# A change to a kernel

A Trainium2 kernel in raw Bass. Each change is traced through the code before it is run; then its result is given, and at the end why.

## The inputs

From the reference program:

~~~python
kernel_name = 'mk_macaron_d1_jaxref_r8_44e826'
~~~

The reference program's inputs, by name, type and shape:

~~~text
L0_attn_x: float32 [1, 2048, 128]
L0_attn_Wq: float32 [128, 128]
L0_attn_bq: float32 [128]
L0_attn_Wk: float32 [128, 128]
L0_attn_bk: float32 [128]
L0_attn_Wv: float32 [128, 128]
L0_attn_bv: float32 [128]
L0_attn_Wo: float32 [128, 128]
L0_attn_bo: float32 [128]
L0_ffn_ln1_w: float32 [128]
L0_ffn_ln2_w: float32 [128]
L0_ffn_wq: float32 [128, 128]
L0_ffn_wk: float32 [128, 64]
L0_ffn_wv: float32 [128, 64]
L0_ffn_wo: float32 [128, 128]
L0_ffn_router_w: float32 [128, 8]
L0_ffn_w_gate: float32 [8, 128, 448]
L0_ffn_w_up: float32 [8, 128, 448]
L0_ffn_w_down: float32 [8, 448, 128]
~~~

## The kernel

This version passes the check below. Parts that the changes do not touch are left out, as marked.

~~~python
import numpy as np
import concourse.bass as bass
from concourse import mybir
F32 = mybir.dt.float32
BF16 = mybir.dt.bfloat16
I32 = mybir.dt.int32
F16 = mybir.dt.float16
ALU = mybir.AluOpType
ACT = mybir.ActivationFunctionType
AX = mybir.AxisListType
T, D = 2048, 128
TT = T // 128
# ... lines 13 to 20 left out
E, M = 8, 448
MC, MR = 4, 112
NLAYER = 3
SCALE = float(1.0 / np.sqrt(np.float32(HD)))
MASKED = -1e30
ONES = float(np.array([0x3F803F80], np.uint32).view(np.float32)[0])
# ... lines 27 to 31 left out
NSLOT = (TOPK * T + E * 127) // 128
# ... lines 33 to 38 left out
def core_schedule():
# ... lines 40 to 57 left out
    operands = [0.0, 0.0] + [float("inf")] * (NG - 2)
# ... lines 59 to 113 left out
        if s < len(steps):
            g, c = chunks[j]
            while j not in ready:
                fill(j, j)
            n = CH - max(0, kt - TPC * c) * 128
            for h in range(HPG):
                u = HPG * s + h
                main(max(exp_at.get(u - SB, 0.0) + hop, ready[j]), n / 2.4 + 3, j)
                act = max(act, pe + hop, values_at.get(s - 2, 0.0) + hop) + 52 + n * 0.83
                exp_at[u] = act
                events.append(("scores", s, j, kt, h))
            if s and g and (c, kt) == (1, 0):
                events.append(("reload", g - 1))
                if g + 1 < NG:
                    operands[g + 1] = pe + 25000
        if s:
            pj, pk = steps[s - 1]
            n = CH - max(0, pk - TPC * chunks[pj][1]) * 128
            masking = 900 if pk >= TPC * chunks[pj][1] else 0
            main(max(exp_at[HPG * s - 1] + hop + masking, sums_copied if pk == 0 else 0.0), 4 * n / 2.4 + 200,
                 min(j, len(chunks) - 1))
            values_at[s - 1] = pe
            events.append(("values", s - 1, pj, pk))
            if pj != j:
                events.append(("evacuate", pj))
                act = max(act, pe + hop) + 600
                sums_copied = act + hop
                late.append(("normalise", pj, act + hop))
    while late:
        run_late(turn % MB)
        turn += 1
    return chunks, events, pe
def macaron_kernel(nc, x_in, w5, b4, vecs, wo_w, rope, router, w_gate, w_up, w_down, out):
    def sb(name, shape, dt=F32):
        return nc.alloc_sbuf_tensor(name, shape, dt)
    xs = sb("xs", [128, TT, D])
    x1 = sb("x1", [128, TT, D])
    hT = sb("hT", [128, T])
    qa = sb("qa", [128, 2, HPG, T], BF16)
    ka = sb("ka", [128, 2, HPG, T], BF16)
    vv = sb("vv", [128, TT, H, HD + 1])
    probs = sb("probs", [128, 2, HPG, CH])
    rtab = probs[:, :, :, :].rearrange("p a h t -> p a (h t)")
    onat = sb("onat", [128, TT, D])
    arena = sb("arena", [128, 11 * CH])
    hn = onat
    def tmp(n):
        return arena[:, n * CH:(n + 1) * CH]
    otf = sb("otf", [128, 2, CH])
    rec = sb("rec", [128, 2, CH])
    w5s = otf[:, :, :].rearrange("p a t -> p (a t)")[:, 0:5 * D].rearrange("p (w d) -> p w d", w=5)
    b4s = sb("b4s", [128, 7])
    vbc = sb("vbc", [128, 2, D])
    wos = sb("wos", [128, D + 1])
    rts = sb("rts", [128, E])
    wgu = sb("wgu", [128, E, 2 * M])
    wds = sb("wds", [128, E, MC, D])
    h2 = arena[:, 0:T].rearrange("p (t d) -> p t d", d=D)
    moves = arena[:, T:T + NK * NSLOT // 2].bitcast(F16).rearrange("p (k u) -> p k u", k=NK)
    xr0 = T + NK * NSLOT // 2
    xring = arena[:, xr0:xr0 + XR * (D + TOPK)].rearrange("p (b c) -> p b c", b=XR)
    places = rtab[:, 0, :].bitcast(F16).rearrange("p (k c) -> p k c", k=NK)
    xt = hT[:, 0:2 * 128].rearrange("p (b t) -> p b t", b=2)
    obuf = hT[:, 256:256 + OR * D].rearrange("p (b d) -> p b d", b=OR)
    number = sb("number", [128, TOPK, TT])
# ... lines 179 to 184 stand in the diff
    posb = sb("posb", [128, 2, NK], I32)
    slot_f = sb("slot_f", [128, 4, NSLOT])
    to_row = sb("to_row", [128, NSLOT], I32)
    from_row = sb("from_row", [128, NSLOT], I32)
    below = sb("below", [128, 128])
    ones = sb("ones", [128, 128])
    kstep = sb("kstep", [128, TT])
    jstep = sb("jstep", [128, NSLOT])
    before = sb("before", [128, E, E])
    inti = sb("inti", [128, NSLOT + TT + NK + 128], I32)
    rw = sb("rw", [128, NSLOT * E])
    cnt = sb("cnt", [128, 4, E])
    posf = sb("posf", [128, TOPK, TT])
    posi = sb("posi", [128, TOPK, TT], I32)
    etf = sb("etf", [128, NSLOT])
    eti = sb("eti", [128, NSLOT], I32)
    identf = sb("identf", [128, 128])
    identb = sb("identb", [128, 128], BF16)
    mask_rows = sb("mask_rows", [128, 128], BF16)
    revi = sb("revi", [128, E], mybir.dt.int32)
    rev = sb("rev", [128, E])
    stats = sb("stats", [128, TT, 6])
    mv = sb("mv", [128, TT, 2])
    rst = sb("rst", [128, 4, TT])
    mpart = sb("mpart", [128, MD, HPG, TPC, NC])
    mx = sb("mx", [128, MD, 16])
    m3 = arena[0:16, CH:CH + MD * 3 * 64].bitcast(BF16).rearrange("p (j l t) -> p j l t", j=MD, l=3)
    mr = arena[0:16, 0:128]
    rden = sb("rden", [128, TPC, HPG, 1])
    gw = rec[:, :, :].rearrange("p a (b t e) -> p (a b) t e", t=TT, e=E)
    gs = sb("gs", [128, 6, TT])
    ps = nc.alloc_psum_tensor("ps", [128, 8, CH], F32)
    pflat = probs[:, :, :, :].rearrange("p a h t -> p (a h t)")
    sgb = [pflat[0:MR, i * CH:(i + 1) * CH] for i in (0, 1)]
    atb = [pflat[0:MR, i * CH:(i + 1) * CH] for i in (2, 3)]
    wcur = pflat[:, 4 * CH:4 * CH + 4 * M].rearrange("p (b m) -> p b m", b=2)
    qsplit = nc.dram_tensor("qsplit", [3, 128, T], BF16, kind="Internal").ap()
    ksplit = nc.dram_tensor("ksplit", [5, 128, T], BF16, kind="Internal").ap()
    guard = nc.dram_tensor("guard", [MD, 3, 16, 128], BF16, kind="Internal").ap()
    tokens = nc.dram_tensor("tokens", [T, D + TOPK], F32, kind="Internal").ap()
    results = nc.dram_tensor("results", [TOPK * T, D], F32, kind="Internal").ap()
    weights_loaded = nc.alloc_semaphore("weights_loaded")
    sems = []
    def sem(name):
        s = nc.alloc_semaphore(name)
        sems.append(s)
        return s
    x_loaded = sem("x_loaded")
    const_ready = sem("const_ready")
    dve_s = sem("dve_s")
    pool_s = sem("pool_s")
    variance_ready = sem("variance_ready")
    table_loaded = [sem(f"table_loaded{c}") for c in range(NC)]
    x1_ready = sem("x1_ready")
    stats_ready = sem("stats_ready")
    roots_ready = sem("roots_ready")
    normed = sem("normed")
    tokens_turned = sem("tokens_turned")
    tokens_copied = sem("tokens_copied")
    projected = sem("projected")
    terms_ready = sem("terms_ready")
    rotated = sem("rotated")
    part0_ready = sem("part0_ready")
    remainder_ready = sem("remainder_ready")
    part1_ready = sem("part1_ready")
    part2_ready = sem("part2_ready")
    values_projected = sem("values_projected")
    values_ready = sem("values_ready")
    parts_stored = [sem(f"parts_stored{k}") for k in range(PB)]
    vectors_loaded = sem("vectors_loaded")
    wo_loaded = sem("wo_loaded")
    next_loaded = sem("next_loaded")
    guard_zeroed = sem("guard_zeroed")
    chunk_loaded = [sem(f"chunk_loaded{c}") for c in range(NC)]
    group_loaded = [sem(f"group_loaded{g}") for g in range(NG)]
    scores_ready = sem("scores_ready")
    probs_ready = sem("probs_ready")
    masked = sem("masked")
    values_weighted = sem("values_weighted")
    filler_ready = sem("filler_ready")
    filler_used = sem("filler_used")
    maxima_ready = sem("maxima_ready")
    guard_split = sem("guard_split")
    guard_ready = [sem(f"guard_ready{k}") for k in range(MD)]
    guard_stored = [sem(f"guard_stored{k}") for k in range(MD)]
    output_copied = sem("output_copied")
    output_normalised = sem("output_normalised")
    dve_core_s = sem("dve_core_s")
    dve_router_s = sem("dve_router_s")
    residual_added = sem("residual_added")
    squares_ready = sem("squares_ready")
    squares_done = sem("squares_done")
    root_ready = sem("root_ready")
    h2_ready = sem("h2_ready")
    h2_turned = sem("h2_turned")
    h2_copied = sem("h2_copied")
    logits_ready = sem("logits_ready")
    gap_ready = sem("gap_ready")
# ... lines 283 to 288 stand in the diff
    places_ready = sem("places_ready")
    slots_ready = sem("slots_ready")
    tokens_stored = sem("tokens_stored")
    tile_turned = sem("tile_turned")
    tile_copied = sem("tile_copied")
    expert_copied = sem("expert_copied")
    gate_up_ready = sem("gate_up_ready")
    silu_ready = sem("silu_ready")
    act_ready = sem("act_ready")
    down_ready = sem("down_ready")
    out_copied = sem("out_copied")
    tile_loaded = [sem(f"tile_loaded{k}") for k in range(XR)]
    results_stored = [sem(f"results_stored{k}") for k in range(OR)]
    results_loaded = [sem(f"results_loaded{c}") for c in range(NC)]
    seconds_loaded = [sem(f"seconds_loaded{c}") for c in range(NC)]
    halved = sem("halved")
    output_stored = sem("output_stored")
    sum_ready = sem("sum_ready")
    swdge_sems = range(tile_loaded[0].num, results_stored[-1].num + 1)
    all_sems = range(min(s.num for s in sems), max(s.num for s in sems) + 1)
    assert len(all_sems) == len(sems)
    chunks, events, _ = core_schedule()
    def group_end(g):
        return HPG * sum(TPC * (c + 1) for gg, c in chunks if gg <= g)
    pbuf = [arena[:, 8 * CH:11 * CH][:, k * 3 * CH // 2:(k + 1) * 3 * CH // 2] for k in (0, 1)]
    pbuf.append(rec[:, :, :].rearrange("p a t -> p (a t)")[:, 0:3 * CH // 2])
    spare = x1[:, :, :].rearrange("p t d -> p (t d)")
    pbuf += [spare[:, 0:3 * CH // 2], spare[:, 3 * CH // 2:3 * CH]]
    def terms(i):
        return tmp(2 * (i % 4)), tmp(2 * (i % 4) + 1)
    def parts(i):
        return pbuf[i % PB].bitcast(BF16).rearrange("p (l t) -> p l t", l=3)
    def stored(i):
        return sum(32 if k % 2 else 16 for k in range(i % PB, i + 1, PB))
    def masks_to(j, kt):
        return TPC * j + kt - TPC * chunks[j][1] + 1
    def load_operands(sp, g, cols, done):
        b, heads, rows = g % 2, slice(g * HPG, (g + 1) * HPG), 3 * HD
        for r in range(3):
            for src, at, dst in ((qsplit, 0, qa), (ksplit, r * HD, ka)):
                sp.dma_start(dst[r * rows:(r + 1) * rows, b, :, cols],
                             src.rearrange("l (i h) t -> (l i) h t", h=H)[at:at + rows, heads, cols]
                             ).then_inc(done, 16)
    def guard_rows(b):
        return qa[64:96, b, :, :].rearrange("p h t -> p (h t)").bitcast(F32)
    def key_guard(b):
        return ka[64:96, b, :, :].rearrange("p h t -> p (h t)").bitcast(F32)
    with nc.Block() as block:
        @block.sync
        def _(sp):
            for c in range(NC):
                rows = slice(TPC * c, TPC * (c + 1))
                sp.dma_start(xs[:, rows, :], x_in[c * CH:(c + 1) * CH, :].rearrange("(t p) d -> p t d", p=128)
                             ).then_inc(chunk_loaded[c], 16)
            sp.dma_start(b4s[:, :], b4[NLAYER - 1]).then_inc(next_loaded, 16)
            sp.dma_start(w5s[:, :, :], w5[NLAYER - 1]).then_inc(next_loaded, 16)
            sp.wait_ge(next_loaded, 32)
        @block.gpsimd
        def _(pool):
            pool.memset(key_guard(1), ONES).then_inc(pool_s, 1)
            pool.wait_ge(pool_s, 1)
            n = 1
            for tile, value in ((identf, 0.0), (identb, 0.0), (mask_rows, 0.0)):
                pool.memset(tile[:, :], value).then_inc(pool_s, 1)
                n += 1
            pool.iota(revi[:, :], pattern=[[-1, E]], base=E, channel_multiplier=0).then_inc(pool_s, 1)
# ... lines 355 to 361 left out
            pool.memset(ones[:, :], 1.0).then_inc(pool_s, 1)
# ... lines 363 to 369 left out
            pool.affine_select(out=before[:, :, :], in_=before[:, :, :], compare_op=ALU.is_ge, fill=1.0,
                               base=0, pattern=[[-1, E], [1, E]], channel_multiplier=0).then_inc(const_ready, 1)
# ... lines 372 to 382 left out
        @block.vector
# ... lines 384 to 395 left out
    with nc.Fori(0, NLAYER) as layer:
        with nc.Block() as block:
            @block.sync
# ... lines 399 to 456 left out
            @block.vector
            def _(dve):
# ... lines 459 to 463 left out
                dve.tensor_scalar(rst[:, 0, :], mv[:, :, 1], LN_EPS, None, ALU.add)
                dve.tensor_scalar(rst[:, 1, :], mv[:, :, 1], b4s[:, C_MUL:C_MUL + 1], b4s[:, C_ADD:C_ADD + 1],
                                  ALU.mult, ALU.add).then_inc(variance_ready, 1)
# ... lines 467 to 478 left out
                for i in range(2 * NC):
# ... lines 480 to 484 left out
                    for k in (0, 1):
                        dve.wait_ge(projected, 2 * i + k + 1)
                        dve.scalar_tensor_tensor(terms(i)[k], ps[:, 2 + 2 * which + k, :],
                                                 b4s[:, 2 * which + k:2 * which + k + 1], rtab[:, k, c * CH:(c + 1) * CH],
                                                 ALU.add, ALU.mult).then_inc(terms_ready, 1)
# ... lines 490 to 501 left out
                for ev in events:
# ... lines 503 to 542 left out
                    elif kind == "turn":
                        c = ev[1]
                        dve.tensor_scalar(hT[:, c * CH:(c + 1) * CH], ps[:, bank, :], wos[:, D:D + 1], None,
                                          ALU.add).then_inc(filler_used, 1)
                    elif kind == "project":
# ... lines 548 to 550 left out
                        dve.tensor_tensor(y, ps[:, bank, :].rearrange("p (t d) -> p t d", d=D),
                                          vbc[:, V_BO:V_BO + 1, :].broadcast_to([128, TPC, D]),
                                          ALU.add).then_inc(filler_used, 1)
# ... lines 554 to 556 left out
                        with dve.If(layer == 1):
                            dve.tensor_tensor(xs[:, rows, :], xs[:, rows, :], y, ALU.add).then_inc(residual_added, 1)
# ... lines 559 to 564 left out
                        with dve.If(layer != 1):
                            dve.tensor_tensor(x1[:, rows, :], x1[:, rows, :], y, ALU.add).then_inc(residual_added, 1)
                            dve.wait_ge(residual_added, c + 1)
                            for k in range(TPC):
                                t = TPC * c + k
                                dve.tensor_tensor_reduce(rec[:, 1, k * D:(k + 1) * D], x1[:, t, :], x1[:, t, :],
                                                         1.0, 0.0, ALU.mult, ALU.add, rst[:, 2, t:t + 1]
                                                         ).then_inc(squares_done, 1)
                        dve.wait_ge(squares_done, TPC * (c + 1))
            @block.gpsimd
            def _(pool):
# ... lines 576 to 581 left out
                for i in range(2 * NC):
                    rotation, other = terms(i)
                    pool.wait_ge(terms_ready, 2 * i + 2)
                    pool.tensor_tensor(rotation, rotation, other, ALU.add).then_inc(rotated, 1)
# ... lines 586 to 610 left out
            @block.scalar
# ... lines 612 to 655 left out
            @block.tensor
# ... lines 657 to 766 left out
        with nc.Block() as block:
            @block.tensor
            def _(pe):
                with pe.If(layer != 1):
                    def logits(c):
                        pe.wait_ge(h2_copied, c + 1)
                        for t in range(TPC * c, TPC * (c + 1)):
                            ins = pe.matmul(ps[:, 6, t * E:(t + 1) * E], hT[:, t * 128:(t + 1) * 128], rts[:, :],
# ... lines 775 to 790 left out
                    pe.matmul(ps[:, 7, 0:TT * E], below[:, :], taken, start=True, stop=True)
                    pe.matmul(ps[:, 7, TT * E:2 * TT * E], ones[:, :], taken, start=True, stop=True).then_inc(ranks_ready, 1)
# ... lines 793 to 799 left out
            @block.scalar
# ... lines 801 to 803 left out
                    act.activation(rst[:, 2, :], rst[:, 2, :], ACT.Sqrt).then_inc(root_ready, 1)
                    for c in range(NC):
                        act.wait_ge(h2_turned, c + 1)
                        act.activation(hT[:, c * CH:(c + 1) * CH], ps[:, 4 + c % 2, :], ACT.Copy).then_inc(h2_copied, 1)
                    act.wait_ge(gap_ready, 1)
                    act.activation(gs[:, 0, :], gs[:, 5, :], ACT.Exp).then_inc(gap_exp, 1)
            @block.vector
            def _(dve):
                with dve.If(layer != 1):
                    n = [0]
                    def link(ins):
                        n[0] += 1
                        ins.then_inc(dve_router_s, 1)
                        dve.wait_ge(dve_router_s, n[0])
                    dve.tensor_scalar(rst[:, 2, :], rst[:, 2, :], 1.0 / D, RMS_EPS, ALU.mult, ALU.add).then_inc(squares_ready, 1)
                    dve.wait_ge(root_ready, 1)
                    link(dve.reciprocal(rst[:, 3, :], rst[:, 2, :]))
                    for t in range(TT):
                        dve.scalar_tensor_tensor(h2[:, t, :], x1[:, t, :], rst[:, 3, t:t + 1], vbc[:, V_LN2, :],
                                                 ALU.mult, ALU.mult).then_inc(h2_ready, 1)
                    dve.wait_ge(logits_ready, NC)
                    lg = ps[:, 6, 0:TT * E].rearrange("p (t e) -> p t e", e=E)
                    shape = [128, TT, E]
                    def wide(k):
                        return gs[:, k, :].rearrange("p (t o) -> p t o", o=1).broadcast_to(shape)
                    revb = rev[:, :].rearrange("p (o e) -> p o e", o=1).broadcast_to(shape)
                    def pick(src, dst, peak, at):
                        link(dve.tensor_reduce(gs[:, peak, :], src, axis=AX.X, op=ALU.max))
                        link(dve.tensor_tensor(gw[:, 7, :, :], src, wide(peak), ALU.is_equal))
                        link(dve.tensor_tensor(gw[:, 7, :, :], gw[:, 7, :, :], revb, ALU.mult))
                        link(dve.tensor_reduce(gs[:, at, :], gw[:, 7, :, :], axis=AX.X, op=ALU.max))
                        link(dve.tensor_tensor(dst, revb, wide(at), ALU.is_equal))
                    pick(lg, gw[:, 2, :, :], 2, 3)
                    link(dve.scalar_tensor_tensor(gw[:, 3, :, :], gw[:, 2, :, :], MASKED, lg, ALU.mult, ALU.add))
                    pick(gw[:, 3, :, :], gw[:, 4, :, :], 4, 3)
                    dve.tensor_tensor(gw[:, 5, :, :], gw[:, 2, :, :], gw[:, 4, :, :], ALU.add).then_inc(taken_ready, 1)
                    dve.tensor_tensor(gs[:, 5, :], gs[:, 4, :], gs[:, 2, :], ALU.subtract).then_inc(gap_ready, 1)
                    dve.wait_ge(gap_exp, 1)
                    link(dve.tensor_scalar(gs[:, 1, :], gs[:, 0, :], 1.0, None, ALU.add))
                    link(dve.reciprocal(gs[:, 2, :], gs[:, 1, :]))
                    dve.tensor_scalar(top_w[:, :, 0], gs[:, 2, :], 0.5, None, ALU.mult)
                    dve.scalar_tensor_tensor(top_w[:, :, 1], gs[:, 2, :], 0.5, gs[:, 0, :], ALU.mult, ALU.mult).then_inc(weights_ready, 1)
                    dve.wait_ge(ranks_ready, 1)
                    tot = gw[:, 0, :, :]
                    link(dve.tensor_copy(tot, ps[:, 7, TT * E:2 * TT * E].rearrange("p (t e) -> p t e", e=E)))
                    a, b = tot, 3
                    step = 1
                    while step < TT:
                        dst = gw[:, b, :, :]
                        dve.tensor_copy(dst[:, 0:step, :], a[:, 0:step, :])
                        link(dve.tensor_tensor(dst[:, step:TT, :], a[:, step:TT, :], a[:, 0:TT - step, :], ALU.add))
                        a, b = dst, 10 - b
                        step *= 2
                    total = a[:, TT - 1:TT, :]
                    link(dve.tensor_tensor(gw[:, 6, :, :], a, tot, ALU.subtract))
                    over = rw[:, 0:E * TT].rearrange("p (e k) -> p e k", e=E)
                    link(dve.tensor_tensor(over, total.rearrange("p o e -> p e o").broadcast_to([128, E, TT]),
                                           kstep[:, :].rearrange("p (o k) -> p o k", o=1).broadcast_to([128, E, TT]),
                                           ALU.is_gt))
                    link(dve.tensor_reduce(cnt[:, 0, :], over, axis=AX.X, op=ALU.add))
                    tri = rw[:, 0:E * E].rearrange("p (e f) -> p e f", e=E)
                    link(dve.tensor_tensor(tri, cnt[:, 0:1, :].broadcast_to([128, E, E]), before[:, :, :], ALU.mult))
                    link(dve.tensor_reduce(cnt[:, 1, :], tri, axis=AX.X, op=ALU.add))
                    link(dve.tensor_tensor(cnt[:, 2, :], cnt[:, 0, :], cnt[:, 1, :], ALU.add))
                    past = rw[:, 0:NSLOT * E].rearrange("p (j e) -> p j e", e=E)
# ... lines 869 to 875 stand in the diff
                                           ps[:, 7, 0:TT * E].rearrange("p (t e) -> p t e", e=E), ALU.add))
                    link(dve.tensor_tensor(gw[:, 3, :, :], gw[:, 6, :, :], gw[:, 2, :, :], ALU.mult))
                    link(dve.tensor_tensor(gw[:, 7, :, :], gw[:, 6, :, :], gw[:, 4, :, :], ALU.mult))
                    dve.tensor_reduce(posf[:, 0, :], gw[:, 3, :, :], axis=AX.X, op=ALU.add)
                    link(dve.tensor_reduce(posf[:, 1, :], gw[:, 7, :, :], axis=AX.X, op=ALU.add))
                    link(dve.tensor_copy(posi[:, :, :], posf[:, :, :]))
                    at = posi[:, :, :].rearrange("p k t -> p (k t)")
                    dve.tensor_scalar(posb[:, 0, :], at, 7, None, ALU.arith_shift_right)
                    link(dve.tensor_scalar(posb[:, 1, :], at, 127, None, ALU.bitwise_and))
                    link(dve.tensor_copy(posr[:, :, :], posb[:, :, :]))
                    def each(a, n):
                        return a.rearrange("p (k o) -> p k o", o=1).broadcast_to([128, NK, n])
                    def place(q):
                        ks = slice(8 * q, 8 * q + 8)
                        dve.tensor_tensor(places[:, ks, :],
                                          posr[:, 1, ks].rearrange("p (k o) -> p k o", o=1).broadcast_to([128, 8, 128]),
                                          column[:, :].rearrange("p (o c) -> p o c", o=1).broadcast_to([128, 8, 128]),
                                          ALU.is_equal).then_inc(places_ready, 1)
                    hit = onat[:, :, :].rearrange("p t d -> p (t d)")[:, 0:NK * NSLOT].rearrange("p (k u) -> p k u", k=NK)
                    link(dve.tensor_tensor(hit, each(posr[:, 0, :], NSLOT),
                                           jstep[:, :].rearrange("p (o u) -> p o u", o=1).broadcast_to([128, NK, NSLOT]),
                                           ALU.is_equal))
                    place(0)
                    dve.tensor_tensor(moves, hit, each(number[:, :, :].rearrange("p k t -> p (k t)"), NSLOT),
                                      ALU.mult).then_inc(moves_ready, 1)
                    for q in range(1, NK // 8):
                        place(q)
                    dve.wait_ge(slots_ready, 1)
# ... lines 904 to 917 stand in the diff
                    sp.wait_ge(h2_ready, TT)
                    rows = tokens.rearrange("(t p) d -> p t d", p=128)
                    sp.dma_start(rows[:, :, 0:D], h2).then_inc(tokens_stored, 16)
# ... lines 921 to 927 stand in the diff
                    def gather(u):
                        if u >= XR:
                            pool.wait_ge(tile_turned, u - XR + 1)
                            pool.wait_ge(weight_found, u - XR + 1)
# ... lines 932 to 939 stand in the diff
                        pool.wait_ge(out_copied, u + 1)
                        pool.indirect_dma_start(results, bass.IndirectOffsetOnAxis(ap=to_row[:, u:u + 1], axis=0),
                                                obuf[:, u % OR, :], None, bounds_check=TOPK * T - 1,
                                                oob_is_err=False).then_inc(results_stored[u % OR], 16)
                    for k in range(XR):
                        pool.wait_ge(tile_loaded[k], 16 * len(range(k, NSLOT, XR)))
                    for k in range(OR):
                        pool.wait_ge(results_stored[k], 16 * len(range(k, NSLOT, OR)))
                    pool.wait_ge(halved, NC)
                    for c in range(NC):
                        rows = slice(TPC * c, TPC * (c + 1))
                        pool.wait_ge(results_loaded[c], 16)
                        pool.tensor_tensor(x1[:, rows, :], x1[:, rows, :],
                                           arena[:, c * CH:(c + 1) * CH].rearrange("p (t d) -> p t d", d=D),
                                           ALU.add).then_inc(sum_ready, 1)
                    pool.dma_reset(swdge_sems)
            @block.sync
            def _(sp):
                with sp.If(layer != 1):
                    for k in range(OR):
                        sp.wait_ge(results_stored[k], 16 * len(range(k, NSLOT, OR)))
                    for c in range(NC):
                        rows = slice(c * CH, (c + 1) * CH)
                        sp.dma_start(arena[:, rows].rearrange("p (t d) -> p t d", d=D),
                                     results[rows, :].rearrange("(t p) d -> p t d", p=128)
                                     ).then_inc(results_loaded[c], 16)
                with sp.If(layer == NLAYER - 1):
                    for c in range(NC):
                        sp.wait_ge(residual_added, NC + c + 1)
                        sp.dma_start(out[c * CH:(c + 1) * CH, :].rearrange("(t p) d -> p t d", p=128),
                                     xs[:, TPC * c:TPC * (c + 1), :]).then_inc(output_stored, 16)
                    sp.wait_ge(output_stored, 16 * NC)
            @block.tensor
            def _(pe):
                def turn(u):
                    pe.wait_ge(tile_loaded[u % XR], 16 * (u // XR + 1))
                    if u:
# ... lines 977 to 982 stand in the diff
                        if 1 <= i and i + 1 < NSLOT:
                            turn(i + 1)
                        if i < NSLOT:
                            experts.append(pe.value_load(eti[0:1, i:i + 1], min_val=0, max_val=E - 1))
                            pe.wait_ge(expert_copied, i + 1)
                            pe.wait_ge(tile_copied, i + 1)
                            if i >= 2:
                                pe.wait_ge(act_ready, i - 1)
                            for b in (0, 1):
                                for k in range(MC):
                                    ins = pe.matmul(ps[0:MR, 2 * (i % 2) + b, k * 128:(k + 1) * 128],
                                                    wcur[:, i % 2, b * M + k * MR:b * M + (k + 1) * MR],
                                                    xt[:, i % 2, :], start=True, stop=True)
                                ins.then_inc(gate_up_ready, 1)
                        if i == 0:
                            turn(1)
                        if i >= 1:
                            u = i - 1
                            pe.wait_ge(act_ready, u + 1)
                            if u >= 2:
                                pe.wait_ge(out_copied, u - 1)
                            for k in range(MC):
                                ins = pe.matmul(ps[:, 4 + u % 2, 0:D], atb[u % 2][:, k * 128:(k + 1) * 128],
                                                wds[0:MR, bass.ds(experts[u], 1), k, :].rearrange("p o d -> p (o d)"),
                                                start=k == 0, stop=k == MC - 1)
                            ins.then_inc(down_ready, 1)
            @block.scalar
            def _(act):
                def copy_turned(u):
                    act.wait_ge(tile_turned, u + 1)
                    if u >= 2:
                        act.wait_ge(gate_up_ready, 2 * (u - 1))
                    act.activation(xt[:, u % 2, :], ps[:, 7, 0:128], ACT.Copy).then_inc(tile_copied, 1)
                with act.If(layer != 1):
                    def copy_expert(u):
                        expert = act.value_load(eti[0:1, u:u + 1], min_val=0, max_val=E - 1)
                        if u >= 2:
                            act.wait_ge(gate_up_ready, 2 * (u - 1))
# ... lines 1021 to 1036 stand in the diff
                        rows = slice(T + c * CH, T + (c + 1) * CH)
                        act.dma_start(arena[:, rows].rearrange("p (t d) -> p t d", d=D),
                                      results[rows, :].rearrange("(t p) d -> p t d", p=128)
                                      ).then_inc(seconds_loaded[c], 16)
            @block.vector
            def _(dve):
                with dve.If(layer != 1):
                    for c in range(NC):
                        rows = slice(TPC * c, TPC * (c + 1))
                        dve.scalar_tensor_tensor(x1[:, rows, :], x1[:, rows, :], 0.5, xs[:, rows, :],
                                                 ALU.mult, ALU.add).then_inc(halved, 1)
                    def weight(u):
                        dve.wait_ge(tile_loaded[u % XR], 16 * (u // XR + 1))
                        if u:
                            dve.wait_ge(weight_found, u)
# ... lines 1052 to 1057 stand in the diff
                            dve.wait_ge(silu_ready, i + 1)
                            dve.wait_ge(gate_up_ready, 2 * i + 2)
                            if i >= 2:
                                dve.wait_ge(down_ready, i - 1)
                            dve.tensor_tensor(atb[i % 2], sgb[i % 2], ps[0:MR, 2 * (i % 2) + 1, :],
                                              ALU.mult).then_inc(act_ready, 1)
                            if i + 1 < NSLOT:
                                weight(i + 1)
                        if i >= 1:
                            u = i - 1
                            dve.wait_ge(weight_found, u + 1)
                            dve.wait_ge(down_ready, u + 1)
                            if u >= OR:
                                dve.wait_ge(results_stored[u % OR], 16 * (u // OR))
                            dve.tensor_scalar(obuf[:, u % OR, :], ps[:, 4 + u % 2, 0:D], slot_w[:, u % XR:u % XR + 1], None,
                                              ALU.mult).then_inc(out_copied, 1)
                    for c in range(NC):
                        rows = slice(TPC * c, TPC * (c + 1))
                        dve.wait_ge(seconds_loaded[c], 16)
                        dve.wait_ge(sum_ready, c + 1)
                        dve.tensor_tensor(xs[:, rows, :], x1[:, rows, :],
                                          arena[:, T + c * CH:T + (c + 1) * CH].rearrange("p (t d) -> p t d", d=D),
                                          ALU.add).then_inc(residual_added, 1)
                        dve.wait_ge(residual_added, NC + c + 1)
                        for t in range(TPC * c, TPC * (c + 1)):
                            dve.bn_stats(stats[:, t, :], xs[:, t, :]).then_inc(stats_ready, 1)
                        dve.wait_ge(stats_ready, TPC * (c + 1))
                        for t in range(TPC * c, TPC * (c + 1)):
                            dve.bn_aggr(mv[:, t, :], stats[:, t, :]).then_inc(squares_done, 1)
                    dve.wait_ge(squares_done, 2 * TT)
        nc.all_engine_barrier(sems_to_clear=all_sems)
def rotary_tables():
    i = np.arange(HD // 2, dtype=np.float32)
    pos = np.arange(T, dtype=np.float32)
    ffn = pos[:, None] * (np.float32(1.0) / np.float32(10000.0) ** (2 * i / np.float32(HD)))[None, :]
    att = pos[:, None] * (np.float32(10000.0) ** (np.float32(-2.0) * i / np.float32(HD)))[None, :]
    tabs = []
    for angle, sign in ((ffn, -1.0), (att, 1.0), (ffn, -1.0)):
        angle = angle.astype(np.float32)
        cos, sin = np.cos(angle), np.sin(angle)
        c8 = np.concatenate([cos, cos], 1).T
        s8 = np.concatenate([np.float32(sign) * sin, sin], 1).T
        tabs.append(np.stack([np.repeat(c8, H, 0), np.repeat(s8, H, 0)], 1))
    return np.ascontiguousarray(np.stack(tabs).astype(np.float32))
def kernel(**inputs):
    import concourse.bacc as bacc
    from concourse.bass_utils import run_bass_kernel_spmd as run
    v = {k: np.asarray(a) for k, a in inputs.items()}
    f = "L0_ffn_"
    a = "L0_attn_"
    other_half = np.arange(H * HD).reshape(H, 2, HD // 2)[:, ::-1, :].reshape(-1)
    rep = H // (v[f + "wk"].shape[1] // HD)
    def heads(w):
        return np.repeat(w.reshape(D, -1, HD), rep, axis=1).reshape(D, H * HD)
    fq, fk, fv = v[f + "wq"], heads(v[f + "wk"]), heads(v[f + "wv"])
    ffn5 = np.stack([fq, fq[:, other_half], fk, fk[:, other_half], fv], 1)
    aq, ak, av = v[a + "Wq"].T, v[a + "Wk"].T, v[a + "Wv"].T
    att5 = np.stack([aq, aq, ak, ak, av], 1)
    zero, one = np.zeros(D, np.float32), np.ones(D, np.float32)
    b_ffn = np.stack([zero] * 4, 1)
    b_att = np.stack([v[a + "bq"], v[a + "bq"], v[a + "bk"], v[a + "bk"]], 1)
    c_ffn = np.stack([v[f + "ln1_w"], one * np.float32(1.0 + RMS_EPS), one * np.float32(RMS_EPS * LN_EPS)], 1)
    c_att = np.stack([one, one, one * np.float32(LN_EPS)], 1)
    v_ffn = np.concatenate([zero, v[f + "ln2_w"]])
    v_att = np.concatenate([v[a + "bo"], one])
# ... lines 1123 to 1147 left out
~~~

## The check

Each version is built for the chip and then run in the instruction-level simulator with its race detector on. The run must end, and the outputs must be finite and agree with the reference within bounds. A version can fail by a data race, a semaphore race, a deadlock, NaN or inf, wrong values, a read of memory that it has not written, or a refusal by the build. The simulator fills memory that was never written with NaN and refuses most reads of bytes that still belong to an earlier tile.

## Change 1, to the kernel above

~~~diff
--- before.py
+++ after.py
@@ -179,6 +179,7 @@
     column = sb("column", [128, 128])
     top_w = sb("top_w", [128, TT, TOPK])
     choice = sb("choice", [128, NSLOT, TOPK])
+    table = sb("table", [128, 1])
     slot_w = sb("slot_w", [128, XR + 1])
     product = sb("product", [128, TOPK])
     posr = sb("posr", [128, 2, NK])
@@ -283,6 +284,9 @@
     gap_exp = sem("gap_exp")
     weights_ready = sem("weights_ready")
     weight_found = sem("weight_found")
+    rows_found = sem("rows_found")
+    targets_found = sem("targets_found")
+    experts_found = sem("experts_found")
     taken_ready = sem("taken_ready")
     ranks_ready = sem("ranks_ready")
     moves_ready = sem("moves_ready")
@@ -869,7 +873,7 @@
                     link(dve.tensor_tensor(past, jstep[:, :].rearrange("p (j o) -> p j o", o=1).broadcast_to([128, NSLOT, E]),
                                            cnt[:, 2:3, :].broadcast_to([128, NSLOT, E]), ALU.is_ge))
                     link(dve.tensor_reduce(etf[:, :], past, axis=AX.X, op=ALU.add))
-                    dve.tensor_scalar(eti[:, :], etf[:, :], float(E - 1), None, ALU.min)
+                    dve.tensor_scalar(eti[:, :], etf[:, :], float(E - 1), None, ALU.min).then_inc(experts_found, 1)
                     link(dve.tensor_scalar(cnt[:, 3, :], cnt[:, 1, :], 128.0, None, ALU.mult))
                     link(dve.tensor_tensor(gw[:, 6, :, :], gw[:, 6, :, :], cnt[:, 3:4, :].broadcast_to([128, TT, E]), ALU.add))
                     link(dve.tensor_tensor(gw[:, 6, :, :], gw[:, 6, :, :],
@@ -904,14 +908,14 @@
                     found = ps[:, 4, 0:NSLOT]
                     link(dve.tensor_copy(slot_f[:, 0, :], found))
                     link(dve.scalar_tensor_tensor(slot_f[:, 1, :], slot_f[:, 0, :], -1.0, slot_f[:, 0, :], ALU.mult, ALU.max))
-                    dve.tensor_scalar(from_row[:, :], slot_f[:, 1, :], -1.0, 0.0, ALU.add, ALU.max)
+                    dve.tensor_scalar(from_row[:, :], slot_f[:, 1, :], -1.0, 0.0, ALU.add, ALU.max).then_inc(rows_found, 1)
                     dve.tensor_scalar(choice[:, :, 0], slot_f[:, 0, :], 0.0, None, ALU.is_gt)
                     dve.tensor_scalar(choice[:, :, 1], slot_f[:, 0, :], 0.0, None, ALU.is_lt)
                     dve.tensor_scalar(slot_f[:, 2, :], slot_f[:, 0, :], 0.0, float(T), ALU.is_lt, ALU.mult)
                     link(dve.tensor_scalar(slot_f[:, 3, :], slot_f[:, 0, :], 0.0, float(TOPK * T + 1), ALU.is_equal, ALU.mult))
                     link(dve.tensor_tensor(slot_f[:, 2, :], slot_f[:, 2, :], slot_f[:, 1, :], ALU.add))
                     link(dve.scalar_tensor_tensor(slot_f[:, 1, :], slot_f[:, 2, :], -1.0, slot_f[:, 3, :], ALU.add, ALU.add))
-                    dve.tensor_scalar(to_row[:, :], slot_f[:, 1, :], 0.0, None, ALU.max)
+                    dve.tensor_scalar(to_row[:, :], slot_f[:, 1, :], 0.0, None, ALU.max).then_inc(targets_found, 1)
             @block.sync
             def _(sp):
                 with sp.If(layer != 1):
@@ -921,7 +925,6 @@
                     sp.wait_ge(weights_ready, 1)
                     sp.dma_start(rows[:, :, D:D + TOPK], top_w[:, :, :]).then_inc(tokens_stored, 16)
                     sp.wait_ge(tokens_stored, 32)
-        with nc.Block() as block:
             @block.gpsimd
             def _(pool):
                 with pool.If(layer != 1):
@@ -932,8 +935,11 @@
                         pool.indirect_dma_start(xring[:, u % XR, :], None, tokens,
                                                 bass.IndirectOffsetOnAxis(ap=from_row[:, u:u + 1], axis=0)
                                                 ).then_inc(tile_loaded[u % XR], 16)
+                    pool.wait_ge(tokens_stored, 32)
+                    pool.wait_ge(rows_found, 1)
                     for u in range(XR - 2):
                         gather(u)
+                    pool.wait_ge(targets_found, 1)
                     for u in range(NSLOT):
                         if u + XR - 2 < NSLOT:
                             gather(u + XR - 2)
@@ -977,6 +983,7 @@
                         pe.wait_ge(tile_copied, u)
                     pe.transpose(ps[:, 7, 0:128], xring[:, u % XR, 0:D], identf[:, :]).then_inc(tile_turned, 1)
                 with pe.If(layer != 1):
+                    pe.wait_ge(experts_found, 1)
                     turn(0)
                     experts = []
                     for i in range(NSLOT + 1):
@@ -1021,16 +1028,21 @@
                         act.activation(wcur[:, u % 2, :], wgu[:, bass.ds(expert, 1), :].rearrange("p o m -> p (o m)"),
                                        ACT.Copy).then_inc(expert_copied, 1)
                     act.wait_ge(weights_loaded, 64)
+                    act.wait_ge(experts_found, 1)
                     copy_expert(0)
+                    copy_expert(1)
+                    act.activation(table[:, :], ones[:, 0:1], ACT.Silu)
                     copy_turned(0)
                     for i in range(NSLOT):
-                        if i + 1 < NSLOT:
+                        if 1 <= i and i + 1 < NSLOT:
                             copy_turned(i + 1)
                             copy_expert(i + 1)
                         act.wait_ge(gate_up_ready, 2 * i + 1)
                         if i >= 2:
                             act.wait_ge(act_ready, i - 1)
                         act.activation(sgb[i % 2], ps[0:MR, 2 * (i % 2), :], ACT.Silu).then_inc(silu_ready, 1)
+                        if i == 0:
+                            copy_turned(1)
                     for k in range(OR):
                         act.wait_ge(results_stored[k], 16 * len(range(k, NSLOT, OR)))
                     for c in range(NC):
@@ -1052,6 +1064,7 @@
                         dve.tensor_tensor_reduce(product[:, :], xring[:, u % XR, D:D + TOPK], choice[:, u, :],
                                                  1.0, 0.0, ALU.mult, ALU.add, slot_w[:, u % XR:u % XR + 1]
                                                  ).then_inc(weight_found, 1)
+                    dve.wait_ge(targets_found, 1)
                     weight(0)
                     for i in range(NSLOT + 1):
                         if i < NSLOT:
~~~

### Trace

1. The hunks, in order.
 - `table = sb("table", [128, 1])`: a new F32 tile, 4 bytes per partition.
 - `rows_found`, `targets_found`, `experts_found`: three new semaphores between `weight_found` and `taken_ready`.
 - VectorE: the writers of `eti`, `from_row` and `to_row` each gain one increment.
 - `with nc.Block() as block:` is removed ahead of the gather code, so routing and experts share a block.
 - GpSimd: waits on `tokens_stored` 32 and `rows_found` 1 before the first gathers, and on `targets_found` 1 before the slot loop.
 - TensorE: waits on `experts_found` 1 before `turn(0)`.
 - ScalarE: waits on `experts_found`; `copy_expert(1)` moves ahead of `copy_turned(0)`; a Silu into `table` is added; `copy_turned(1)` moves behind Silu 0.
 - VectorE: waits on `targets_found` 1 before `weight(0)`.

2. Semaphore declarations. `swdge_sems = range(tile_loaded[0].num, results_stored[-1].num + 1)` is bounded by names whose neighbours do not change, and the new names lie before them. All three come from `sem(...)`, so `sems` and `all_sems` both grow by three and the length assertion still balances. `sems_to_clear=all_sems` zeroes them at the end of every layer. The increments and waits all sit under `layer != 1`, so layer 1 neither waits nor counts. Layers 0 and 2 each count from 0 to 1.

3. Do the new increments collide with `link`? The `eti`, `from_row` and `to_row` instructions had no increment and were not wrapped in `link`, so each has exactly one now and `n[0]` still matches `dve_router_s`. One producer and one target value of 1 leave no ambiguity in the waits.

4. What did the removed block end order? It ordered every routing access before every expert access. The list to check is `eti`, `from_row`, `to_row`, `choice`, `x1`, DRAM `tokens`, and the aliases in `hT`, `arena`, `probs` and PSUM. The diff leaves two functions for SyncE, TensorE, ScalarE and VectorE in one block. Their registration code is not printed; read in program order, routing comes first on each engine.

5. Indices. TensorE and ScalarE both use `value_load(eti...)` only after `experts_found`, which fires when the `eti` write completes. GpSimd's first gather reads `from_row` after `rows_found`. The first scatter, which reads `to_row`, is behind `targets_found`. `choice` has no increment of its own, but its two writes precede a linked `slot_f` instruction on VectorE and then `to_row`; `weight(0)` waits on the last. The Trainium skill's VectorE page warns that the pipeline drain alone does not make a same-engine read-after-write safe; the wait in `link` on that `slot_f` instruction supplies the required semaphore, and the explicit `targets_found` wait covers the writes again.

6. DRAM `tokens`. SyncE issues two DMAs, columns 0:D and then D:D+TOPK, 16 each. GpSimd waits for 32, the full sum of both, so partial increments cannot let it pass. This matches the DMA page's warning that only the full count shows that the data landed.

7. `arena`. NSLOT = (4096 + 1016) // 128 = 39. NK is 32, since `posr` is filled from the 2 x 16 positions. `h2` covers words 0:2048, `moves` covers 2048:2672 (32 * 39 / 2 = 624), and `xring` begins at 2672. An early gather therefore touches neither `h2` nor `moves`. The final loads overwrite 0:2048 and 2048:4096 after all `results_stored` counts. Every stored slot descends from `from_row`, which follows `slots_ready`, so the routing reads are behind it; SyncE itself has also waited for `tokens_stored` 32.

8. `probs`. Could early `copy_expert(0)` and `copy_expert(1)` overwrite `places`? `places` is 32 * 128 fp16 elements, or 2048 words: pflat 0:2048. `wcur` starts at 4 * CH = 2048 and has 4 * 448 = 1792 words. The two are disjoint. `sgb` and `atb` do lie in 0:2048. Silu 0 writes there after `gate_up_ready` 1, which descends from tile 0, then `rows_found`, then VectorE's wait on `slots_ready`. The TensorE slot lines are left out, but `slots_ready` guards VectorE's read of `found`, their result. Only the ScalarE copies move early, and they use the disjoint half.

9. `hT`. `xt` is columns 0:256 and `obuf` follows. Router logits read all of `hT`. ScalarE writes `xt` only after `tile_turned` 1, a later TensorE instruction, and the skill's TensorE page states that matmuls complete in program order. VectorE writes `obuf` after `down_ready`, later still. `x1` is halved by VectorE after its own `h2` reads, with many completed link waits in between; GpSimd waits for `halved`.

10. PSUM. Bank 7 holds ranks and then the turned tiles. VectorE's last printed read of ranks is the linked add into `gw[:, 6, :, :]`, before `from_row`. `turn(0)` waits for `tile_loaded[0]`, so that read is complete. Bank 4 holds `found`; its linked copy completes before `rows_found`, and down 0 comes far later. Bank 6 is read by `pick` before any gather. Banks 0 to 3 take gate and up after tile 0 has been copied. No bank collision remains on these chains.

11. The reordered ScalarE queue, by hand.
 - Start: expert 0, expert 1 (`expert_copied` 2), dummy Silu, `copy_turned(0)` after `tile_turned` 1.
 - TensorE i=0: both counts suffice, gate/up 0 gives `gate_up_ready` 2, then `turn(1)` after `tile_copied` 1.
 - ScalarE i=0: waits for gate 1, Silu 0, then `copy_turned(1)` after `tile_turned` 2 makes `tile_copied` 2.
 - i=1: TensorE's `turn(2)` needs `tile_copied` 2; ScalarE then copies tile and expert 2 after `gate_up_ready` 2. Gate/up 1 needs both counts at 2, already met. Silu 1 waits for `gate_up_ready` 3.
 - i=20: tile and expert 21 wait for gate count 40, made by tile 19; Silu 20 waits for 41.
 - i=37 copies tile and expert 38; i=38 copies none and waits for 77. Each index from 0 to 38 is copied once.

12. Does `copy_turned(1)` behind Silu 0 close a cycle? Silu 0 needs only gate/up 0, which needs `tile_copied` 1 and `expert_copied` 1. `turn(1)` sits after that on TensorE. Down 0 comes after `turn(2)` and gate/up 1; VectorE's product 0 needs only Silu 0, `gate_up_ready` 2 and no down result. No edge returns, so there is no deadlock.

13. Do the new waits stall routing? ScalarE finishes the routing Exp before waiting for `experts_found`. TensorE's ranks and slots work precedes its second function. VectorE itself makes `targets_found` before waiting on it. GpSimd has no printed routing work in this block. `weights_loaded` 64 is an old wait, made no earlier than routing's end on ScalarE.

14. The dummy Silu reads `ones[:, 0:1]`, filled by the GpSimd memset in the opening block, and writes `[128, 1]` F32 in SBUF, legal for ScalarE. Nothing reads `table`, and its only rewrite is on the same engine past a layer barrier. Silu is already used.

15. Weighing. Each lost ordering is replaced by a chain through `experts_found`, `rows_found`, `targets_found` or `tokens_stored`, or, for VectorE's halving of `x1`, is kept by its own link waits. The riskiest new access is the early ScalarE write of `wcur` while routing still uses `places`; `pflat[:, 4 * CH:4 * CH + 4 * M]` closes it by starting where `places` ends. Residual doubt lies in left-out router lines and in two functions per engine in one block. The forecast is a pass.

Verdict before the run: it passes the check (chance of passing: 87 in 100).

### Result

The version passed the check. It also gave the right result on a Trainium2 chip.

## Why change 1 passed

A near version read memory that it had not written, or went out of bounds:

~~~text
RuntimeError: Attempt to read data for sbuf tensor from_row (id: 33) accessed memory that's uninitialized
~~~

From that version to this one (the hunks that bear on the fault; 2 others are left out):

~~~diff
--- before.py
+++ after.py
@@ -873,5 +874,5 @@
                                            cnt[:, 2:3, :].broadcast_to([128, NSLOT, E]), ALU.is_ge))
                     link(dve.tensor_reduce(etf[:, :], past, axis=AX.X, op=ALU.add))
-                    dve.tensor_scalar(eti[:, :], etf[:, :], float(E - 1), None, ALU.min)
+                    dve.tensor_scalar(eti[:, :], etf[:, :], float(E - 1), None, ALU.min).then_inc(experts_found, 1)
                     link(dve.tensor_scalar(cnt[:, 3, :], cnt[:, 1, :], 128.0, None, ALU.mult))
                     link(dve.tensor_tensor(gw[:, 6, :, :], gw[:, 6, :, :], cnt[:, 3:4, :].broadcast_to([128, TT, E]), ALU.add))
@@ -908,5 +909,5 @@
                     link(dve.tensor_copy(slot_f[:, 0, :], found))
                     link(dve.scalar_tensor_tensor(slot_f[:, 1, :], slot_f[:, 0, :], -1.0, slot_f[:, 0, :], ALU.mult, ALU.max))
-                    dve.tensor_scalar(from_row[:, :], slot_f[:, 1, :], -1.0, 0.0, ALU.add, ALU.max)
+                    dve.tensor_scalar(from_row[:, :], slot_f[:, 1, :], -1.0, 0.0, ALU.add, ALU.max).then_inc(rows_found, 1)
                     dve.tensor_scalar(choice[:, :, 0], slot_f[:, 0, :], 0.0, None, ALU.is_gt)
                     dve.tensor_scalar(choice[:, :, 1], slot_f[:, 0, :], 0.0, None, ALU.is_lt)
@@ -915,5 +916,5 @@
                     link(dve.tensor_tensor(slot_f[:, 2, :], slot_f[:, 2, :], slot_f[:, 1, :], ALU.add))
                     link(dve.scalar_tensor_tensor(slot_f[:, 1, :], slot_f[:, 2, :], -1.0, slot_f[:, 3, :], ALU.add, ALU.add))
-                    dve.tensor_scalar(to_row[:, :], slot_f[:, 1, :], 0.0, None, ALU.max)
+                    dve.tensor_scalar(to_row[:, :], slot_f[:, 1, :], 0.0, None, ALU.max).then_inc(targets_found, 1)
             @block.sync
             def _(sp):
@@ -935,6 +936,9 @@
                                                 bass.IndirectOffsetOnAxis(ap=from_row[:, u:u + 1], axis=0)
                                                 ).then_inc(tile_loaded[u % XR], 16)
+                    pool.wait_ge(tokens_stored, 32)
+                    pool.wait_ge(rows_found, 1)
                     for u in range(XR - 2):
                         gather(u)
+                    pool.wait_ge(targets_found, 1)
                     for u in range(NSLOT):
                         if u + XR - 2 < NSLOT:
@@ -980,4 +984,5 @@
                     pe.transpose(ps[:, 7, 0:128], xring[:, u % XR, 0:D], identf[:, :]).then_inc(tile_turned, 1)
                 with pe.If(layer != 1):
+                    pe.wait_ge(experts_found, 1)
                     turn(0)
                     experts = []
@@ -1024,8 +1029,11 @@
                                        ACT.Copy).then_inc(expert_copied, 1)
                     act.wait_ge(weights_loaded, 64)
+                    act.wait_ge(experts_found, 1)
                     copy_expert(0)
+                    copy_expert(1)
+                    act.activation(table[:, :], ones[:, 0:1], ACT.Silu)
                     copy_turned(0)
                     for i in range(NSLOT):
-                        if i + 1 < NSLOT:
+                        if 1 <= i and i + 1 < NSLOT:
                             copy_turned(i + 1)
                             copy_expert(i + 1)
@@ -1055,4 +1065,5 @@
                                                  1.0, 0.0, ALU.mult, ALU.add, slot_w[:, u % XR:u % XR + 1]
                                                  ).then_inc(weight_found, 1)
+                    dve.wait_ge(targets_found, 1)
                     weight(0)
                     for i in range(NSLOT + 1):
~~~

The place easiest to break is the first gather. Removing `with nc.Block() as block:` removes the boundary that held GpSimd back until VectorE had written `from_row`. Here `from_row` is written with `.then_inc(rows_found, 1)`, and GpSimd runs `pool.wait_ge(rows_found, 1)` before `gather(u)`. Since `from_row` follows VectorE's `slots_ready` wait, the gathers also stay behind the slot search.

The near version has the blocks merged, as the line numbers of the printed hunks show, but has neither that increment nor that wait. Its message names `from_row` as uninitialised. The likely reader is `IndirectOffsetOnAxis(ap=from_row[:, u:u + 1], axis=0)`, since no other printed line reads it. The rule is in the skill pages: engines run in parallel and are ordered only by semaphores.

The near version also lacks the `tokens_stored`, `targets_found` and `experts_found` waits; failures from those are not run. In the passing version the full `tokens_stored` count of 32 covers both 16-count DMAs, which is the DMA page's rule. The early copies into `wcur` start at 4 * CH = 2048, where the 2048 words of `places` end. The pass on the chip is a given result, separate from the simulator pass.

The trace in hindsight. The forecast was right. Step 5 decided it, pairing each index buffer with its semaphore; step 6 covers `tokens`.

Step 12 is false in "VectorE's product 0 needs only Silu 0": VectorE's in-order queue also puts `targets_found` and `weight(0)`, with its `tile_loaded[0]` wait, before it. "Silu 0 needs only gate/up 0" is false likewise: `copy_expert(1)` and the dummy Silu come first on ScalarE. Neither adds a cycle.

Recounted: 5112 // 128 = 39, 2048 + 624 = 2672, gate counts 40 and 77.

Steps 8 and 13 lean on left-out TensorE router lines, and step 4 on two functions per engine in program order; the result settles these doubts for this version.

To carry over. When a block boundary is removed, check every buffer that crossed it for a completion increment on its writer (for a DMA, its own full count), or, where the writer is a compute instruction, on a later compute instruction of that engine, with a wait on it, direct or through other engines, before its first reader, index buffers of indirect DMAs included, and for the same between its last reader and a later overwrite.
